# A change to a kernel

A Trainium2 kernel in raw Bass. Each change is traced through the code before it is run; then its result is given, and at the end why.

## The inputs

The reference program's inputs, by name, type and shape:

~~~text
x: float32 [1250, 768]
src: int32 [41250]
dst: int32 [41250]
L0_gnn_W1: float32 [1024, 768]
L0_gnn_att_src1: float32 [8, 128]
L0_gnn_att_dst1: float32 [8, 128]
L0_gnn_b1: float32 [1024]
L0_gnn_W2: float32 [768, 1024]
L0_gnn_att_src2: float32 [1, 768]
L0_gnn_att_dst2: float32 [1, 768]
L0_gnn_b2: float32 [768]
L0_ffn_phi: float32 [4, 1024, 768]
L0_ffn_w1: float32 [4, 768, 384]
L0_ffn_b1: float32 [4, 384]
L0_ffn_w2: float32 [4, 384, 768]
L0_ffn_b2: float32 [4, 768]
~~~

## The kernel

This version passes the check below. Parts that the changes do not touch are left out, as marked.

~~~python
import itertools
import math
import numpy as np
import concourse.bass as bass
from concourse import mybir
F32 = mybir.dt.float32
F16 = mybir.dt.float16
I32 = mybir.dt.int32
ALU = mybir.AluOpType
ACT = mybir.ActivationFunctionType
AX_X = mybir.AxisListType.X
ds = bass.ds
P = 128
N = 1250
NT = -(-N // P)
NP = NT * P
# ... lines 17 to 20 left out
D = 768
KD = D // P
HEADS = 8
C1 = HEADS * P
KC = C1 // P
EXPERTS = 4
SLOTS = 1024
HID = 384
KH = HID // P
ST = EXPERTS * SLOTS // P
STE = SLOTS // P
HALF = N // 2
BANK = 512
CHUNKS = ((0, 512), (512, 512), (1024, N - 1024))
# ... lines 35 to 51 left out
FIRST_HALF = 640
# ... lines 53 to 58 left out
S_NORM = 256.0
S_WEIGHT = 1024.0
S_ACT = 32.0
S_PROB = 4096.0
S_COMB = 1.0
S_TURN = 64.0
def at_least(eng, sem, value):
    if not isinstance(value, int) or value > 0:
        eng.wait_ge(sem, value)
def split_product(eng, out, lhs, rhs, first, last):
    (lh, ll), (rh, rl) = lhs, rhs
    eng.matmul(out, lh, rh, start=first, stop=False, skip_group_check=True)
    eng.matmul(out, lh, rl, start=False, stop=False, skip_group_check=True)
    return eng.matmul(out, ll, rh, start=False, stop=last, skip_group_check=True)
# ... lines 73 to 83 left out
        self.nc, self.at = nc, -(-nc.sbuf_base // 64) * 64
# ... lines 85 to 92 left out
def build(nc, x, edges, w1t, att1, gb1, w2t, att2, gb2, phi, fw1, fb1, fw2, fb2, out):
    mem = Memory(nc)
    taken = []
    def sem(name):
        taken.append(nc.alloc_semaphore(name=name))
        return taken[-1]
# ... lines 99 to 103 left out
    const = constants(nc, mem, sem)
    scratch = {
        "a1": nc.dram_tensor("a1_rows", [HEADS * NT, P], F32).ap(),
        "inv": nc.dram_tensor("inv_rows", [HEADS * len(DST_CHUNKS), BANK], F32).ap(),
        "a2": nc.dram_tensor("a2_rows", [2, NP], F32).ap(),
        "row_max": nc.dram_tensor("row_max_rows", [NT, P], F32).ap(),
        "logits": nc.dram_tensor("logits_t", [ST, P, N], F32).ap(),
        "x1": nc.dram_tensor("x1", [NP, D], F32).ap(),
    }
    v2 = [mem(f"v2_{q}", [P, KC, 2], F16) for q in ("hi", "lo")]
    base = mem.at
    xw_both = mem("xw", [P, NT, 2, EXPERTS * HID], F16)
    after_xw = mem.at
    mem.at = after_xw - NT * NP * 4
    ln_c = mem("ln_c", [P, NT, NP], F32)
    assert mem.at == after_xw
    mem.at = base
    pn = mem("pn", [P, 2, 2, NP], F16)
    assert mem.at <= after_xw - NT * NP * 4
    mem.at = after_xw - NT * NP * 4
    pt = mem("pt", [P, NT, 2, NT, P], F16)
    assert mem.at == after_xw
    h1 = mem("h1", [P, HEADS, 2, NP], F16)
    after_h1 = mem.at
    mem.at = after_xw + 2 * NP * 2
# ... lines 129 to 132 left out
    temps = mem.at
    early = Memory(nc)
    early.at = base
    mem.at = temps
    in_s, in_bias = sem("in_s"), sem("in_bias")
    first_stage(nc, mem, early, sem, const, x, edges, w1t, att1, w2t, att2, gb1, h, nad1, scratch["a1"], s_row1,
                in_s, bias_col, in_bias, v2, ln_c)
    assert early.at <= after_xw
    mem.at = temps
    attend_heads(nc, mem, sem, const, ln_c, h, h1, nad1, s_row1, in_s, bias_col, in_bias, scratch["a1"],
                 scratch["inv"])
    new_part()
    mem.at = after_xw
    x2t = [mem(f"x2t_{q}", [P, KD, NP], F16) for q in ("hi", "lo")]
    temps = mem.at
    xw = [xw_both[:, :, half, :] for half in range(2)]
    h1t = [h1[:, :, half, :] for half in range(2)]
# ... lines 150 to 158 stand in the diff
    hid = [mem("hid_hi", [P, ST, HID + 2], F16), mem("hid_lo", [P, ST, HID], F16)]
    end_hid = mem.at
    slots_top = mem("slots_top", [P, NP], F32)
    after_top = mem.at
    mem.at = base
    comb = mem("comb", [P, EXPERTS * KH, 2, NP], F16)
    end_comb = mem.at
    assert end_comb == after_xw
    logits_in = mem("logits_in", [P, STE // 2, 2, FIRST_HALF], F32)
    after_logits = mem.at
    assert after_logits <= temps
# ... lines 170 to 176 stand in the diff
    rows = mem("rows", [P, NT // 2, KH, 2, P], F16)
    after_rows = mem.at
    mem.at = after_logits
    wf2 = [mem(f"wf2_{k}", [P, D], F32) for k in range((end_running - mem.at) // (D * 4))]
    assert mem.at <= end_running
    in_w2 = sem("in_expert_w2")
    late_at = (nc.sbuf_usable_end - (EXPERTS * KH - len(wf2)) * D * 4) // 64 * 64
    mem.at = late_at - EARLY_WEIGHTS * 2 * D * 2
    early_wt = [[mem(f"wt2_{k}_{q}", [P, D], F16) for q in ("hi", "lo")] for k in range(EARLY_WEIGHTS)]
    mem.at = end_running
    wt2 = early_wt + [[mem(f"wt2_{k}_{q}", [P, D], F16) for q in ("hi", "lo")]
                      for k in range(EARLY_WEIGHTS, EXPERTS * KH)]
    assert mem.at <= end_hid
    mem.at = after_rows
    wf2, made = combine(nc, mem, sem, slots_top, hid, comb, sums, rows, wt2, logits_in, scratch["logits"], wf2,
                        late_at, fw2, in_w2, in_logits, last)
    mem.at = before_rows
    y = mem("y", [P, 2, D], F32)
    assert mem.at <= after_rows
    mem.at = after_rows
    expert_outputs(nc, mem, sem, comb, sums, rows, y, made, wf2, wt2, in_w2, fb2, scratch["x1"], out, const["ident"])
    assert mem.at <= late_at
def constants(nc, mem, sem):
    ident = mem("ident", [P, P], F32)
    picks = mem("picks", [P, EXPERTS, EXPERTS], F32)
# ... lines 202 to 208 left out
    with nc.Block() as block:
        @block.gpsimd
        def _(eng):
# ... lines 212 to 221 left out
            eng.affine_select(out=ident[:, :], in_=ident[:, :], compare_op=ALU.not_equal, fill=1.0,
                              base=0, pattern=[[-1, P]], channel_multiplier=1).then_inc(made, 1)
# ... lines 224 to 228 left out
def first_stage(nc, mem, early, sem, const, rows, edges, w1t, att1, w2t, att2, bias, h, nad, a_rows, s_row, in_s,
                bias_col, in_bias, v2, ln_c):
    XS, XT, RING, PIECE = 4, 3, 3, 6
# ... lines 232 to 234 left out
    MOST = NT * -(-ET // GROUP)
# ... lines 236 to 243 left out
    early.at = early_at
    attb = early("attb", [P, 2, D], F32)
    w2f = early("w2f", [P, D], F32)
    early.at = early_end
# ... lines 248 to 250 left out
    mem.at = wt_at
# ... lines 252 to 255 left out
    mem.at = after_wt - PIECE * HALF_PADDED * 2 // 32 * 32
# ... lines 257 to 259 left out
    mem.at = after_rows
    number = mem("number", [P, 3, N], F32)
    after_one = mem.at
    mem.at = after_wt
# ... lines 264 to 266 left out
    mem.at = after_one
# ... lines 268 to 286 left out
    mem.at = at_tiles
    minus_dst = mem("minus_dst", [P, ETP], F32)
    assert mem.at <= after_tiles
    mem.at = after_tiles
# ... lines 291 to 299 left out
    in_x, in_w1, in_att, in_attb, in_w2f = (
        [sem(f"fs_in_x{i}") for i in range(XS)], [sem(f"fs_in_w1_{i}") for i in range(KD)], sem("fs_in_att"),
        sem("fs_in_attb"), sem("fs_in_w2"))
    stats_ready, mean_ready, dev_ready, rstd_ready, normed_ready = (
# ... lines 304 to 322 left out
    with nc.psum_tensor("fs", [P, 8, BANK], F32) as banks, nc.Block() as block:
        x_out = banks[:, 0:2, :].rearrange("p b n -> p (b n)")
# ... lines 325 to 330 left out
        def spans(eng, shifts):
            eng.wait_ge(bounds_ready, 2)
            first = 0
            for j in range(NT):
                last = eng.value_load(bounds[0:1, 0, j:j + 1], min_val=1, max_val=MOST)
# ... lines 336 to 349 left out
        def _(eng):
            def load_x(t):
                if t >= XS:
                    eng.wait_ge(normed_ready, t - XS + 1)
# ... lines 354 to 406 left out
        def _(eng):
# ... lines 408 to 516 left out
            def logits():
# ... lines 518 to 615 left out
        def _(eng):
# ... lines 617 to 637 left out
            def log(j, g):
# ... lines 639 to 641 left out
                eng.activation(lns[:, j % 2, :], number[:, j % 3, :], ACT.Ln, bias=const["none"][:, 0:1],
                               scale=2.0).then_inc(ln_ready, 1)
# ... lines 644 to 692 left out
        def _(eng):
            zeros = const["zeros"]
            def turn_x(t):
# ... lines 696 to 698 left out
                for k in range(KD):
                    mm = eng.transpose(x_out[:, k * P:(k + 1) * P], normed[:, t % 2, k * P:(k + 1) * P],
                                       const["ident"][:, :])
                mm.then_inc(x_turned, 1)
            def product(t):
# ... lines 704 to 707 left out
                for k in range(KD):
                    if t == 0:
                        eng.wait_ge(wt_lo, k + 1)
                    for c in range(2):
                        cols = slice(c * BANK, (c + 1) * BANK)
                        mm = split_product(eng, h_out(t)[:, cols], [q[:, t % XT, k, :] for q in xt],
# ... lines 714 to 734 left out
            def open_counts(g, stop):
                for a, n in CHUNKS_HALF:
                    mm = eng.matmul(counts(g)[:, a:a + n], minus_level[:, :], level[:, 0:n],
# ... lines 738 to 742 left out
            for j, first, last, _ in spans(eng, False):
# ... lines 744 to 747 left out
                with eng.Fori(first, last) as g:
                    eng.wait_ge(bank_read, g + 1)
                    open_counts(g, False)
                    for b in range(PIECES):
                        for i in range(PIECE):
# ... lines 753 to 758 left out
                            for a, n in CHUNKS_HALF:
                                mm = eng.matmul(counts(g)[:, a:a + n], one_dst[:, place(b, i), :],
# ... lines 761 to 767 left out
def attend_heads(nc, mem, sem, const, ln_c, h, h1, nad, s_row, in_s, bias_col, in_bias, a_rows, inv_rows):
    STEPS = HEADS * NT
    RING = 3
    base = mem("base", [P, 2, NP], F32)
    q = mem("q", [P, RING, NP], F32)
    pt = mem("pt", [P, NT, NT, P], F32)
    top, neg_top, den, scaled, factor = (
        mem(n, [P, STEPS], F32) for n in ("top", "neg_top", "den", "scaled", "factor"))
# ... lines 776 to 804 left out
    with (
        nc.psum_tensor("at_r", [P, 3 * BANK], F32) as rp,
        nc.psum_tensor("at_t", [P, 3 * BANK], F32) as tp,
        nc.psum_tensor("at_o", [P, 2, BANK], F32) as op,
        nc.Block() as block,
    ):
# ... lines 811 to 837 left out
        def _(eng):
            eng.memset(q[:, :, N:NP], 0.0).then_inc(pads, 1)
# ... lines 840 to 847 left out
        def _(eng):
            def relu(k):
# ... lines 850 to 853 left out
                eng.activation(rp[:, 0:N], s_row[:, head % 2, 0:N], ACT.Relu, bias=nad[:, k:k + 1],
                               scale=-0.8).then_inc(relu_ready, 1)
# ... lines 856 to 867 left out
            eng.activation(bias_act[:, :], bias_col[:, :], ACT.Copy, scale=S_ACT).then_inc(bias_ready, 1)
            relu(0)
            for k in range(STEPS + NT):
                if k + 1 < STEPS:
                    relu(k + 1)
                if k < STEPS:
                    eng.wait_ge(neg_ready, k + 1)
                    eng.activation(q[:, k % RING, 0:N], q[:, k % RING, 0:N], ACT.Exp,
                                   bias=neg_top[:, k:k + 1], accum_out=den[:, k:k + 1]).then_inc(p_ready, 1)
                if 1 <= k <= STEPS:
                    eng.wait_ge(p_turned, 3 * k)
                    eng.activation(pt[:, (k - 1) % NT, 2 * BANK // P:NT, :].rearrange("p t n -> p (t n)"),
                                   tp[:, 2 * BANK:NP], ACT.Copy).then_inc(read_top, 1)
                if k in chunk_ends:
                    add_tiny(chunk_ends[k])
                if k == STEPS:
# ... lines 884 to 886 left out
                    eng.activation(inv[:, LAST % 2, 0:n * P], tp[:, 0:n * P], ACT.Copy).then_inc(inv_read, 1)
# ... lines 888 to 890 left out
        def _(eng):
            eng.wait_ge(pads, 1)
            eng.wait_ge(bias_ready, 1)
            def logits(k):
# ... lines 895 to 903 left out
            def read_turned(k):
                for b, read in enumerate((read_low, read_mid)):
                    eng.wait_ge(p_turned, 3 * k + b + 1)
                    eng.tensor_copy(pt[:, k % NT, b * (BANK // P):(b + 1) * (BANK // P), :]
                                    .rearrange("p t n -> p (t n)"),
                                    tp[:, b * BANK:(b + 1) * BANK]).then_inc(read, 1)
# ... lines 910 to 926 left out
            def low(g):
                head, a, n = chunk_tiles(g)
                eng.wait_ge(h1_hi, g + 1)
                eng.tensor_tensor(h1[:, head, 1, a * P:(a + n) * P], op[:, g % 2, 0:n * P],
                                  h1[:, head, 0, a * P:(a + n) * P], ALU.subtract).then_inc(h1_lo, 1)
# ... lines 932 to 950 left out
        def _(eng):
            for k in range(STEPS + NT):
                if k < STEPS:
                    eng.wait_ge(p_ready, k + 1)
                    for b, read in enumerate((read_low, read_mid, read_top)):
                        if k >= 1:
                            eng.wait_ge(read, k)
                        for t in range(b * (BANK // P), min((b + 1) * (BANK // P), NT)):
                            mm = eng.transpose(tp[:, t * P:(t + 1) * P], q[:, k % RING, t * P:(t + 1) * P],
                                               const["ident"][:, :])
                        mm.then_inc(p_turned, 1)
                if k == STEPS + 1:
# ... lines 963 to 965 left out
                    for i in range(n):
                        mm = eng.matmul(tp[:, i * P:(i + 1) * P], const["ones"][:, :], spread[:, i * P:(i + 1) * P],
                                        start=True, stop=True)
                    mm.then_inc(inv_turned, 1)
                for g, first, units in slices(k):
                    head, a, n = chunk_tiles(g)
                    if first == 0:
                        last = head * NT + a + n
                        for read in (read_low, read_mid, read_top):
                            eng.wait_ge(read, last)
                        if g >= 2:
                            eng.wait_ge(h1_lo, g - 1)
                    for t in range(first, first + units):
                        mm = eng.matmul(op[:, g % 2, 0:n * P], h[:, head, t, :], pt[:, a:a + n, t, :],
                                        start=t == 0, stop=t == NT - 1, skip_group_check=True)
# ... lines 981 to 987 stand in the diff
    THIRDS = ((0, THIRD), (THIRD, THIRD), (2 * THIRD, N - 2 * THIRD))
    Z_BEHIND = {0: 1, 1: 2, 3: 3, 4: 4, 6: 5, 7: 6}
    staged_at = mem.at
    w2f = mem("w2f", [P, RING, D], F32)
    after_staged = mem.at
    mem.at = staged_at
    ew1f = mem("ew1f", [P, 2, W], F32)
    assert mem.at <= after_staged
    mem.at = after_staged
    w2 = [mem(f"w2_{q}", [P, KC, D], F16) for q in ("hi", "lo")]
    s_row = mem("s_row", [P, NP], F32)
    q = mem("q", [P, 2, NP], F32)
    base = mem("base", [P, 2, NP], F32)
    after_soft = mem.at
    mem.at = after_soft - 2 * NP * 4
    ph = [mem(f"ph_{q}", [P, 2, KD, P], F16) for q in ("hi", "lo")]
    phf = mem("phf", [P, 2, KD, P], F32)
    after_phi = mem.at
    mem.at = after_staged
    ew1 = [mem(f"ew1_{q}", [P, KD, W], F16) for q in ("hi", "lo")]
    normed = mem("normed", [P, D], F32)
    assert mem.at <= after_soft
    nn = [half[:, 1, :, :].rearrange("p k n -> p (k n)") for half in ph]
    mem.at = after_soft
    res = mem("res", [P, 2, D], F32)
    bias_all = mem("bias_all", [P, D], F32)
    a_row = base[0:2, 1, :]
    dcol, nad, top, neg_top, den, scaled, factor = (
        mem(n, [P, NT], F32) for n in ("dcol", "nad", "top", "neg_top", "den", "scaled", "factor"))
# ... lines 1017 to 1022 left out
    padded, a_done, a_read, a_kept, in_s, in_d = (
        sem("sl_padded"), sem("sl_a"), sem("sl_a_read"), sem("sl_a_kept"), sem("sl_in_s"), sem("sl_in_d"))
# ... lines 1025 to 1028 left out
    z_done, z_hi, z_lo = sem("sl_z"), sem("sl_z_hi"), sem("sl_z_lo")
    in_ew1, ew1_hi, ew1_lo = [sem(f"sl_in_ew1_{i}") for i in range(2)], sem("sl_ew1_hi"), sem("sl_ew1_lo")
    in_bias, in_x, saved = sem("sl_in_bias"), [sem(f"sl_in_x{i}") for i in range(2)], [
        sem(f"sl_saved{i}") for i in range(2)]
    scaled_ready, factor_ready, biased, out_done, rows_ready = (
        sem("sl_scaled"), sem("sl_factor"), sem("sl_biased"), sem("sl_out"), sem("sl_rows"))
    stats_ready, mean_ready, dev_ready, rstd_ready, normed_ready = (
        sem("sl_stats"), sem("sl_mean"), sem("sl_dev"), sem("sl_rstd"), sem("sl_normed"))
    x2_hi, x2_lo = sem("sl_x2_hi"), sem("sl_x2_lo")
    in_x2 = [sem(f"sl_in_x2_{q}") for q in ("hi", "lo")]
    xw_done, xw_hi, xw_lo = sem("sl_xw"), sem("sl_xw_hi"), sem("sl_xw_lo")
    unturn = 1.0 / (S_ACT * S_TURN)
    to_xw = S_ACT / (S_NORM * S_WEIGHT)
# ... lines 1042 to 1050 stand in the diff
            return z[half][:, t, :].rearrange("p (c n) -> p c n", c=2)
        @block.sync
        def _(eng):
            for k in range(KC):
                if k >= RING:
                    eng.wait_ge(w2_lo, k - RING + 1)
                eng.dma_start(w2f[:, k % RING, :], w2t[k * P:(k + 1) * P, :]).then_inc(in_w2[k % RING], 16)
            eng.wait_ge(a_read, 3)
            eng.wait_ge(padded, 1)
            eng.dma_start(a_rows, a_row).then_inc(a_kept, 16)
            eng.wait_ge(a_kept, 16)
            eng.dma_start(s_row[:, :], a_rows[0:1, :].to_broadcast([P, NP])).then_inc(in_s, 16)
            eng.dma_start(dcol[:, :], a_rows[1, :].rearrange("(t p) -> p t", p=P),
                          allow_slow_non_contiguous=True).then_inc(in_d, 16)
            eng.dma_start(bias_all[:, :], bias.to_broadcast([P, D])).then_inc(in_bias, 16)
            def load_x(j):
                eng.dma_start(res[:, j % 2, :], x_in[j * P:(j + 1) * P, :]).then_inc(in_x[j % 2], 16)
# ... lines 1068 to 1070 left out
            for k in range(KD):
                if k == 2:
                    for j in range(NT):
                        for half, made in enumerate((pn_hi, pn_lo)):
                            eng.wait_ge(made, j + 1)
                            eng.dma_start_transpose(pt[:, j, half, :, :], pn[:, half, j % 2, :])\
                               .then_inc(in_pt[half][j % 2], 16)
                if k >= 2:
                    eng.wait_ge(ew1_lo, k - 1)
                eng.dma_start(ew1f[:, k % 2, :], fw1[:, k, :]).then_inc(in_ew1[k % 2], 16)
            eng.wait_ge(q_ready, NT)
            eng.dma_start(phf[:, 0, :, :], phi[0, :, :, :]).then_inc(in_phi[0], 16)
            for j in range(NT):
                u = j % 2
                eng.wait_ge(rows_ready, j + 1)
                eng.dma_start(x_out[j * P:(j + 1) * P, :], res[:, u, :]).then_inc(saved[u], 16)
                for half, made in enumerate((x2_hi, x2_lo)):
                    eng.wait_ge(made, j + 1)
                    eng.dma_start_transpose(x2t[half][:, :, j * P:(j + 1) * P], nn[half])\
                       .then_inc(in_x2[half], 16)
                if j + 2 < NT:
                    eng.wait_ge(saved[u], 16 * (j // 2 + 1))
                    eng.wait_ge(normed_ready, j + 1)
# ... lines 1094 to 1099 stand in the diff
            for j in range(NT):
                eng.wait_ge(in_s, 16)
                if j >= 2:
                    eng.wait_ge(q_ready, j - 1)
                eng.tensor_tensor(base[:, j % 2, :], s_row[:, :], ln_c[:, j, :], ALU.add)\
                   .then_inc(base_ready, 1)
        @block.scalar
        def _(eng):
            def high_z(t):
                eng.wait_ge(z_done, t + 1)
                eng.activation(z_rows(0, t), z_out(t), ACT.Copy, scale=1.0 / S_WEIGHT).then_inc(z_hi, 1)
            def relu(j):
# ... lines 1112 to 1116 left out
                eng.activation(turned[:, 0:NP], s_row[:, :], ACT.Relu, bias=nad[:, j:j + 1], scale=-0.8)\
                   .then_inc(relu_ready, 1)
            def exponential(j):
                eng.wait_ge(neg_ready, j + 1)
                eng.activation(q[:, j % 2, :], q[:, j % 2, :], ACT.Exp, bias=neg_top[:, j:j + 1],
                               accum_out=den[:, j:j + 1]).then_inc(p_ready, 1)
            def high_p(j):
# ... lines 1124 to 1126 left out
                eng.activation(pn[:, 0, j % 2, :], q[:, j % 2, :], ACT.Copy, scale=S_PROB).then_inc(pn_hi, 1)
# ... lines 1128 to 1148 left out
            def high_ew1(k):
                eng.wait_ge(in_ew1[k % 2], 16 * (k // 2 + 1))
                eng.activation(ew1[0][:, k, :], ew1f[:, k % 2, :], ACT.Copy, scale=S_WEIGHT)\
                   .then_inc(ew1_hi, 1)
            def high_x2(j):
                eng.wait_ge(normed_ready, j + 1)
                if j >= 1:
                    eng.wait_ge(in_x2[0], 16 * j)
                eng.activation(nn[0], normed[:, :], ACT.Copy).then_inc(x2_hi, 1)
            def high_xw(j):
                eng.wait_ge(xw_done, j + 1)
                eng.activation(xw[0][:, j, :], xw_out(j)[:, :], ACT.Copy, scale=to_xw).then_inc(xw_hi, 1)
            for k in range(KD // 2):
                high_ew1(k)
            for j in range(NT):
                if j == 1:
                    high_ew1(3)
                    high_ew1(4)
                if j == 2:
                    high_ew1(5)
                eng.wait_ge(mean_ready, j + 1)
                eng.activation(dev[:, :], mv[:, 1:2], ACT.Sqrt, bias=const["eps"][:, 0:1])\
                   .then_inc(dev_ready, 1)
                high_x2(j)
                if j >= 2:
                    high_xw(j - 2)
# ... lines 1175 to 1180 stand in the diff
            def low_z(t):
                eng.wait_ge(z_hi, t + 1)
                eng.scalar_tensor_tensor(z_rows(1, t), z_out(t), 1.0 / S_WEIGHT, z_rows(0, t),
                                         ALU.mult, ALU.subtract).then_inc(z_lo, 1)
            def logits(j):
                eng.wait_ge(relu_ready, j + 1)
                eng.wait_ge(base_ready, j + 1)
                if j >= 2:
                    eng.wait_ge(pn_lo, j - 1)
                eng.tensor_tensor_reduce(q[:, j % 2, :], turned[:, 0:NP], base[:, j % 2, :], 1.0, -MASK / 2,
# ... lines 1191 to 1194 left out
            def low_p(j):
# ... lines 1196 to 1198 left out
                eng.scalar_tensor_tensor(pn[:, 1, j % 2, :], q[:, j % 2, :], S_PROB, pn[:, 0, j % 2, :],
                                         ALU.mult, ALU.subtract).then_inc(pn_lo, 1)
            for k in range(KC):
                eng.wait_ge(w2_hi, k + 1)
                eng.scalar_tensor_tensor(w2[1][:, k, :], w2f[:, k % RING, :], S_WEIGHT, w2[0][:, k, :],
                                         ALU.mult, ALU.subtract).then_inc(w2_lo, 1)
# ... lines 1205 to 1207 left out
            logits(0)
# ... lines 1209 to 1228 left out
            def low_ew1(k):
                eng.wait_ge(ew1_hi, k + 1)
                eng.scalar_tensor_tensor(ew1[1][:, k, :], ew1f[:, k % 2, :], S_WEIGHT, ew1[0][:, k, :],
                                         ALU.mult, ALU.subtract).then_inc(ew1_lo, 1)
            def low_x2(j):
                eng.wait_ge(x2_hi, j + 1)
                if j >= 1:
                    eng.wait_ge(in_x2[1], 16 * j)
                eng.tensor_tensor(nn[1], normed[:, :], nn[0], ALU.subtract).then_inc(x2_lo, 1)
            def low_xw(j):
                eng.wait_ge(xw_hi, j + 1)
                eng.scalar_tensor_tensor(xw[1][:, j, :], xw_out(j)[:, :], to_xw, xw[0][:, j, :],
                                         ALU.mult, ALU.subtract).then_inc(xw_lo, 1)
            def norm(j):
# ... lines 1243 to 1246 left out
                eng.scalar_tensor_tensor(res[:, u, :], ops[u][:, 0:D], factor[:, j:j + 1], res[:, u, :],
                                         ALU.mult, ALU.add).then_inc(rows_ready, 1)
                eng.wait_ge(rows_ready, j + 1)
# ... lines 1250 to 1257 left out
                eng.tensor_scalar(rstd[:, 1:2], rstd[:, 0:1], S_NORM, None, ALU.mult).then_inc(rstd_ready, 1)
# ... lines 1259 to 1262 left out
                eng.tensor_scalar(normed[:, :], res[:, u, :], mv[:, 0:1], rstd[:, 1:2],
                                  ALU.subtract, ALU.mult).then_inc(normed_ready, 1)
            for k in range(KD // 2):
# ... lines 1266 to 1270 left out
                if j == 2:
                    low_ew1(5)
                norm(j)
                low_x2(j)
                if j >= 2:
                    low_xw(j - 2)
                if 1 <= j < NT - 1:
                    add_bias(j + 1)
            eng.wait_ge(ph_hi, 1)
            eng.scalar_tensor_tensor(ph[1][:, 0, :, :].rearrange("p k n -> p (k n)"),
                                     phf[:, 0, :, :].rearrange("p k n -> p (k n)"), S_WEIGHT,
# ... lines 1282 to 1287 stand in the diff
            def z_half(t, c):
                if t >= 2:
                    eng.wait_ge(z_lo, t - 1)
                for k in range(KC):
                    if t == 0 and c == 0:
                        eng.wait_ge(w2_lo, k + 1)
                    mm = split_product(eng, z_out(t)[:, c, :], [h[:, k, t * P:(t + 1) * P] for h in h1t],
                                       [w[:, k, c * (D // 2):(c + 1) * (D // 2)] for w in w2],
                                       k == 0, k == KC - 1)
                if c == 1:
                    mm.then_inc(z_done, 1)
            for c, (a, n) in enumerate(THIRDS):
                for k in range(KC):
                    mm = split_product(eng, turned3[0:2, c, 0:n], [v[:, k, :] for v in v2],
                                       [h[:, k, a:a + n] for h in h1t], k == 0, k == KC - 1)
            mm.then_inc(a_done, 1)
# ... lines 1304 to 1307 left out
            def attend(j):
                if j >= 2:
                    eng.wait_ge(rows_ready, j - 1)
                for arrived in in_pt:
                    eng.wait_ge(arrived[j % 2], 16 * (j // 2 + 1))
                for t in range(NT):
                    for a, n in WIDTHS:
                        mm = split_product(eng, ops[j % 2][:, a:a + n], [pt[:, j, half, t, :] for half in range(2)],
                                           [half[:, t, a:a + n] for half in z], t == 0, t == NT - 1)
                mm.then_inc(out_done, 1)
# ... lines 1318 to 1327 stand in the diff
                    for c in range(W // BANK):
                        cols = slice(c * BANK, (c + 1) * BANK)
                        mm = split_product(eng, xw_out(j)[:, cols], [h[:, k, j * P:(j + 1) * P] for h in x2t],
                                           [w[:, k, cols] for w in ew1], k == 0, k == KD - 1)
                mm.then_inc(xw_done, 1)
            for j in range(NT):
                attend(j)
                if j >= 2:
# ... lines 1336 to 1344 stand in the diff
    pn = [mem(f"pn_{q}", [P, NP], F16) for q in ("hi", "lo")]
    bias = mem("bias", [P, EXPERTS * HID], F32)
    assert mem.at <= after_phi - 2 * KD * P * (4 + 4)
    mem.at = after_phi
    neg = mem("neg", [P, 2], F32)
    den = mem("den", [P, 4], F32)
    inv = mem("inv", [P, 2], F32)
    g, g1, g2, th = (mem(n, [P, HID], F32) for n in ("g", "g1", "g2", "th"))
# ... lines 1353 to 1359 stand in the diff
    pn_hi, pn_lo = sem("di_pn_hi"), sem("di_pn_lo")
    in_pt = [sem(f"di_in_pt_{q}") for q in ("hi", "lo")]
    pt_hi, pt_lo, h_done, inv_ready, gel, th_ready = (
        sem("di_pt_hi"), sem("di_pt_lo"), sem("di_h"), sem("di_inv"), sem("di_gelu"), sem("di_th"))
    twice, hid_hi, hid_lo = sem("di_twice"), sem("di_hid_hi"), sem("di_hid_lo")
    max_turned, max_col, max_turned2, max_row, row_kept, in_top = (
        sem("di_mt"), sem("di_mc"), sem("di_mt2"), sem("di_mr"), sem("di_row_kept"), sem("di_in_top"))
    top_col = mem("top_col", [P, NT], F32)
# ... lines 1368 to 1378 stand in the diff
            return valid(s) and not (isinstance(s, int) and s == ST - 1)
# ... lines 1380 to 1386 stand in the diff
        def _(eng):
# ... lines 1388 to 1396 stand in the diff
                    eng.wait_ge(lg_ready, s + 1)
                    eng.dma_start(logits[ds(s, 1), :, :], lg[:, u, :]).then_inc(kept[u], 16)
                if here(s):
                    if s == 0:
                        eng.wait_ge(zeroed, 3)
                    at_least(eng, h_done, s)
                    for half, made in enumerate((pn_hi, pn_lo)):
                        eng.wait_ge(made, s + 1)
                        eng.dma_start_transpose(pt[half][:, :, :], pn[half][:, :]).then_inc(in_pt[half], 16)
            for s in range(-1, ST):
                step(s, s % 2)
            eng.wait_ge(l_done, ST)
            for u in range(2):
                eng.wait_ge(kept[u], 16 * (EARLY_LOADS * 2 // 2))
            for i in range(EARLY_LOADS):
                eng.dma_start(logits_in[:, i, :, :], logits[2 * i:2 * i + 2, :, 0:FIRST_HALF]
                              .rearrange("s p n -> p s n")).then_inc(in_logits[i], 16)
            eng.wait_ge(max_row, 1)
            eng.dma_start(max_rows, top_row[:, :]).then_inc(row_kept, 16)
            eng.wait_ge(row_kept, 16)
            eng.dma_start(slots_top[:, :].rearrange("p (t n) -> p t n", t=NT),
                          max_rows.unsqueeze(0).to_broadcast([P, NT, P])).then_inc(in_top, 16)
            for u in range(2):
                eng.wait_ge(kept[u], 16 * (ST // 2))
        @block.gpsimd
        def _(eng):
            eng.memset(p[:, N:NP], 0.0).then_inc(zeroed, 1)
            for half in pn:
                eng.memset(half[:, N:NP], 0.0).then_inc(zeroed, 1)
            eng.memset(running_max[:, :], -3e38).then_inc(max_set, 1)
            eng.wait_ge(max_set, 1)
            eng.memset(hid[0][:, :, HID:HID + 1], 1.0).then_inc(ones_set, 1)
# ... lines 1429 to 1431 left out
        def _(eng):
            def step(s, u):
                w = (u + 1) % 2
                if logits_end(s):
                    eng.wait_ge(turned_ready, 1)
                    eng.wait_ge(h_done, ST - 1)
                    eng.activation(pt[0][:, :, :].rearrange("p t n -> p (t n)"), tp[:, 0:NP],
                                   ACT.Copy, scale=S_PROB).then_inc(pt_hi, 1)
                if more_phi(s):
                    eng.wait_ge(in_phi[w], 16 * ((s + 1 - w) // 2 + 1))
                    at_least(eng, l_done, s)
                    eng.activation(ph[0][:, w, :, :], phf[:, w, :, :], ACT.Copy, scale=S_WEIGHT)\
                       .then_inc(ph_hi, 1)
                if logits_end(s):
                    eng.wait_ge(max_turned2, 1)
                    eng.activation(top_row[:, :], lp[0:NT, NP:NP + P], ACT.Copy, bias=-math.log(S_PROB))\
                       .then_inc(max_row, 1)
                if here(s - 2):
                    eng.wait_ge(gel, 4 * (s - 1))
                    at_least(eng, hid_hi, s - 2)
                    eng.activation(th[:, :], g2[:, :], ACT.Tanh, scale=0.7978845608028654)\
                       .then_inc(th_ready, 1)
                if here(s - 2):
                    eng.wait_ge(twice, s - 1)
                    eng.activation(hid[0][:, ds(s - 2, 1), 0:HID], g1[:, :], ACT.Copy, scale=S_ACT / 2)\
                       .then_inc(hid_hi, 1)
                if valid(s):
                    eng.wait_ge(l_done, s + 1)
                    at_least(eng, max_ready, s - 1)
# ... lines 1461 to 1467 stand in the diff
                    at_least(eng, pn_hi, s)
                    at_least(eng, pn_lo, s)
                    at_least(eng, inv_ready, 2 * (s - 1))
                    eng.activation(p[:, 0:N], lg[:, u, :], ACT.Exp, bias=neg[:, u:u + 1],
                                   accum_out=den[:, u:u + 1]).then_inc(p_ready, 1)
                if here(s):
                    eng.wait_ge(p_ready, s + 1)
                    at_least(eng, in_pt[0], 16 * s)
                    eng.activation(pn[0][:, 0:N], p[:, 0:N], ACT.Copy, scale=S_PROB).then_inc(pn_hi, 1)
            run(eng, step)
        @block.vector
        def _(eng):
            eng.wait_ge(in_bias, 16)
            eng.wait_ge(max_set, 1)
            def step(s, u):
                w = (u + 1) % 2
                if logits_end(s):
                    eng.wait_ge(pt_hi, 1)
                    eng.scalar_tensor_tensor(pt[1][:, :, :].rearrange("p t n -> p (t n)"), tp[:, 0:NP],
                                             S_PROB, pt[0][:, :, :].rearrange("p t n -> p (t n)"),
                                             ALU.mult, ALU.subtract).then_inc(pt_lo, 1)
                if logits_end(s):
                    eng.wait_ge(max_turned, 1)
                    eng.tensor_reduce(top_col[:, :], lp[:, 0:NP].rearrange("p (t n) -> p t n", t=NT),
                                      AX_X, ALU.max).then_inc(max_col, 1)
                if more_phi(s):
                    eng.wait_ge(ph_hi, s + 2)
                    eng.scalar_tensor_tensor(ph[1][:, w, :, :].rearrange("p k n -> p (k n)"),
                                             phf[:, w, :, :].rearrange("p k n -> p (k n)"), S_WEIGHT,
                                             ph[0][:, w, :, :].rearrange("p k n -> p (k n)"),
                                             ALU.mult, ALU.subtract).then_inc(ph_lo, 1)
# ... lines 1499 to 1514 left out
                if here(s - 2):
# ... lines 1516 to 1519 left out
                    eng.wait_ge(hid_hi, k + 1)
                    eng.scalar_tensor_tensor(hid[1][:, ds(k, 1), :], g1[:, :], S_ACT / 2,
                                             hid[0][:, ds(k, 1), 0:HID], ALU.mult, ALU.subtract)\
                       .then_inc(hid_lo, 1)
                if valid(s):
                    eng.wait_ge(lg_ready, s + 1)
                    at_least(eng, neg_ready, s - 1)
                    eng.tensor_reduce(top[:, u:u + 1], lg[:, u, :], AX_X, ALU.max).then_inc(top_ready, 1)
                    eng.wait_ge(top_ready, s + 1)
                    at_least(eng, p_ready, s - 1)
                    eng.tensor_scalar(neg[:, u:u + 1], top[:, u:u + 1], -1.0, None, ALU.mult)\
                       .then_inc(neg_ready, 1)
                    at_least(eng, max_ready, s)
                    eng.tensor_tensor(running_max[:, 0:N], running_max[:, 0:N], lg[:, u, :],
                                      ALU.max).then_inc(max_ready, 1)
                if valid(s):
                    eng.wait_ge(p_ready, s + 1)
                    at_least(eng, gel, 4 * (s - 1))
# ... lines 1538 to 1541 left out
                if here(s):
                    eng.wait_ge(pn_hi, s + 1)
                    at_least(eng, in_pt[1], 16 * s)
                    eng.scalar_tensor_tensor(pn[1][:, 0:N], p[:, 0:N], S_PROB, pn[0][:, 0:N],
                                             ALU.mult, ALU.subtract).then_inc(pn_lo, 1)
            run(eng, step)
            eng.wait_ge(max_ready, ST)
            eng.wait_ge(hid_lo, ST - 1)
            eng.wait_ge(gel, 4 * (ST - 1) + 1)
        @block.tensor
# ... lines 1552 to 1563 stand in the diff
                if logits_end(s):
                    eng.wait_ge(zeroed, 3)
                    eng.wait_ge(p_ready, ST)
                    for t in range(NT):
                        mm = eng.transpose(tp[:, t * P:(t + 1) * P], p[:, t * P:(t + 1) * P],
                                           const["ident"][:, :])
                    mm.then_inc(turned_ready, 1)
                if logits_end(s):
                    eng.wait_ge(max_ready, ST)
                    eng.wait_ge(lg_ready, ST)
                    for t in range(NT):
                        mm = eng.transpose(lp[:, t * P:(t + 1) * P], running_max[:, t * P:(t + 1) * P],
                                           const["ident"][:, :])
                    mm.then_inc(max_turned, 1)
                if valid(s - 1):
                    expert = (s - 1) // STE
                    if logits_end(s):
                        eng.wait_ge(pt_lo, 1)
                    else:
                        for arrived in in_pt:
                            eng.wait_ge(arrived, 16 * s)
                    at_least(eng, gel, 4 * (s - 3) + 1)
                    for t in range(NT):
                        if logits_end(s) and t == NT // 2:
                            eng.wait_ge(max_col, 1)
                            eng.transpose(lp[0:NT, NP:NP + P], top_col[:, :], const["ident"][:, :])\
                               .then_inc(max_turned2, 1)
                        mm = split_product(eng, hp[:, w, 0:HID], [q[:, t, :] for q in pt],
                                           [q[:, t, ds(expert * HID, HID)] for q in xw],
                                           t == 0, t == NT - 1)
                    mm.then_inc(h_done, 1)
# ... lines 1595 to 1597 left out
def combine(nc, mem, sem, top, hid, comb, sums, rows, wt, lt, logits, wf, late_at, fw2, in_w, in_l, last):
# ... lines 1599 to 1602 left out
    RING = 8
# ... lines 1604 to 1606 left out
    mem.at = late_at
    wf = wf + [mem(f"wf2_{k}", [P, D], F32) for k in range(len(wf), EXPERTS * KH)]
    g, g1, g2, th = (last[n] for n in ("g", "g1", "g2", "th"))
    gel, th_ready, twice, hid_hi, hid_lo = (last[n] for n in ("gel", "th_ready", "twice", "hid_hi", "hid_lo"))
# ... lines 1611 to 1616 left out
    def part(G):
        half, expert = divmod(G, EXPERTS)
# ... lines 1619 to 1639 left out
    with nc.psum_tensor("co_c", [P, RING, BANK], F32) as cp, nc.Block() as block:
        @block.sync
        def _(eng):
# ... lines 1643 to 1657 left out
            for G in range(GROUPS):
# ... lines 1659 to 1662 left out
                if G == 2:
                    eng.wait_ge(hid_lo, ST)
# ... lines 1665 to 1670 left out
        def _(eng):
            def step(G, i):
# ... lines 1673 to 1680 left out
                eng.activation(ps[0][:, u, :, 0:w], p[:, u, :, 0:w], ACT.Copy).then_inc(hi_ready, 1)
                if G == 0 and i == 2:
                    eng.wait_ge(gel, 4 * ST)
                    eng.activation(th[:, :], g2[:, :], ACT.Tanh, scale=0.7978845608028654).then_inc(th_ready, 1)
                if G == 0 and i == 3:
                    eng.wait_ge(twice, ST)
                    eng.activation(hid[0][:, ST - 1, 0:HID], g1[:, :], ACT.Copy, scale=S_ACT / 2).then_inc(hid_hi, 1)
            def evict(G, t):
# ... lines 1689 to 1693 left out
                eng.activation(sums[:, a // P + t, expert:expert + 1], cp[:, m % RING, HID:HID + 1], ACT.Copy,
                               scale=S_COMB / S_PROB).then_inc(sum_read, 1)
                eng.activation(rows[:, t, :, 0, :], cp[:, m % RING, 0:HID].rearrange("p (k n) -> p k n", k=KH), ACT.Copy,
                               scale=unscale).then_inc(c_hi, 1)
            def first_weights():
                eng.wait_ge(in_w, 16 * EXPERTS * KH)
                for k in range(EARLY_WEIGHTS):
                    eng.activation(wt[k][0][:, :], wf[k][:, :], ACT.Copy, scale=S_WEIGHT).then_inc(wt_hi, 1)
            walk(step, evict, first_weights)
        @block.vector
        def _(eng):
            def subtract(G, i):
# ... lines 1706 to 1733 left out
            def evict(G, t):
# ... lines 1735 to 1738 left out
                eng.scalar_tensor_tensor(rows[:, t, :, 1, :],
                                         cp[:, m % RING, 0:HID].rearrange("p (k n) -> p k n", k=KH), unscale,
                                         rows[:, t, :, 0, :], ALU.mult, ALU.subtract).then_inc(c_lo, 1)
# ... lines 1742 to 1765 left out
        def _(eng):
            for G in range(GROUPS):
# ... lines 1768 to 1770 left out
                for i in range(STEPS):
                    eng.wait_ge(lo_ready, STEPS * G + i + 1)
                    for t in range(TILES):
# ... lines 1774 to 1778 left out
                        for s in range(2):
# ... lines 1780 to 1786 left out
                            mm = eng.matmul(cp[:, bank, 0:HID + 1], low, hid[0][:, slot, 0:HID + 1],
# ... lines 1788 to 1793 left out
def expert_outputs(nc, mem, sem, comb, sums, rows, y, made, wf, wt, in_w, fb2, x1, out, ident):
    K = EXPERTS * KH
    G = D // 2
    R = EXPERTS
# ... lines 1798 to 1805 left out
    turned, small_hi, small_lo = sem("eo_turned"), sem("eo_small_hi"), sem("eo_small_lo")
# ... lines 1807 to 1809 left out
    with (
        nc.psum_tensor("eo_y", [P, 2, 2 * BANK], F32) as yp,
        nc.psum_tensor("eo_s", [P, 3 * BANK], F32) as tp,
        nc.Block() as block,
    ):
        def banks(u):
# ... lines 1816 to 1878 left out
        def _(eng):
            for arrived in in_comb:
                eng.wait_ge(arrived, 16 * EXPERTS)
            def tile(t, u):
# ... lines 1883 to 1886 left out
                for k in range(K):
                    if isinstance(t, int) and t == 0 and k == EARLY_WEIGHTS:
                        eng.wait_ge(sum_read, EXPERTS * NT)
                        for j in range(NT):
                            mm = eng.transpose(tp[0:R, j * P:(j + 1) * P], sums[:, j, :], ident[:, :])
# ... lines 1892 to 1900 left out
                for c in range(2):
                    last = split_product(eng, yp[:, u, c * BANK:c * BANK + G],
# ... lines 1903 to 1906 left out
def kernel(**inputs):
# ... lines 1908 to 1918 left out
    phi = given["ffn_phi"].reshape(ST, P, KD, P).transpose(0, 3, 2, 1)
# ... lines 1920 to 1935 left out
~~~

## The check

Each version is built for the chip and then run in the instruction-level simulator with its race detector on. The run must end, and the outputs must be finite and agree with the reference within bounds. A version can fail by a data race, a semaphore race, a deadlock, NaN or inf, wrong values, a read of memory that it has not written, or a refusal by the build. The simulator fills memory that was never written with NaN and refuses most reads of bytes that still belong to an earlier tile.

## Change 1, to the kernel above

~~~diff
--- before.py
+++ after.py
@@ -150,9 +150,9 @@
     mem.at = after_h1
     z = [mem(f"z_{q}", [P, NT, D], F16) for q in ("hi", "lo")]
     in_phi = [sem(f"in_phi{i}") for i in range(2)]
-    ph_hi, ph_lo = sem("ph_hi"), sem("ph_lo")
+    ph_hi, ph_lo, l_done = sem("ph_hi"), sem("ph_lo"), sem("l_done")
     phf, ph, after_phi = second_layer(nc, mem, sem, const, ln_c, pn, pt, h1t, z, v2, x2t, xw, w2t, fw1, gb2, x,
-                                      scratch["a2"], scratch["x1"], phi, in_phi, ph_hi, ph_lo)
+                                      scratch["a2"], scratch["x1"], phi, in_phi, ph_hi, ph_lo, l_done)
     mem.at = temps
     running_max = mem("running_max", [P, NP], F32)
     end_running = mem.at
@@ -170,7 +170,7 @@
     in_logits = [sem(f"co_in{i}") for i in range(STE // 2)]
     mem.at = after_top
     last = dispatch(nc, mem, sem, const, x2t, xw, phi, fb1, running_max, hid, scratch["logits"], slots_top,
-                    scratch["row_max"], phf, ph, after_phi, in_phi, ph_hi, ph_lo, logits_in, in_logits)
+                    scratch["row_max"], phf, ph, after_phi, in_phi, ph_hi, ph_lo, l_done, logits_in, in_logits)
     mem.at = after_top
     sums = mem("sums", [P, NT, EXPERTS], F32)
     before_rows = mem.at
@@ -981,7 +981,7 @@
                     if first + units == NT:
                         mm.then_inc(out_done, 1)
 def second_layer(nc, mem, sem, const, ln_c, pn, pt, h1t, z, v2, x2t, xw, w2t, fw1, bias, x_in, a_rows, x_out, phi,
-                 in_phi, ph_hi, ph_lo):
+                 in_phi, ph_hi, ph_lo, l_done):
     RING = 4
     W = EXPERTS * HID
     WIDTHS = ((0, BANK), (BANK, D - BANK))
@@ -1042,9 +1042,10 @@
     with nc.psum_tensor("sl_a", [P, 3, BANK], F32) as turned3, \
             nc.psum_tensor("sl_b", [P, 5, BANK], F32) as five, nc.Block() as block:
         turned = turned3[:, :, :].rearrange("p b n -> p (b n)")
+        first_logits = five[:, 0:3, :].rearrange("p b n -> p (b n)")
         ops = [five[:, 2 * u:2 * u + 2, :].rearrange("p b n -> p (b n)") for u in range(2)]
         def xw_out(j):
-            return turned if j < NT - 1 else five[:, 0:3, :].rearrange("p b n -> p (b n)")
+            return first_logits if j == NT - 2 else turned
         def z_out(t):
             return five[:, 2 * (t % 2):2 * (t % 2) + 2, 0:D // 2]
         def z_rows(half, t):
@@ -1094,6 +1095,8 @@
                     load_x(j + 2)
             for u in range(2):
                 eng.wait_ge(saved[u], 16 * (NT // 2))
+            eng.wait_ge(normed_ready, NT)
+            eng.dma_start(phf[:, 1, :, :], phi[1, :, :, :]).then_inc(in_phi[1], 16)
         @block.gpsimd
         def _(eng):
             eng.memset(base[0:2, 1, N:NP], 0.0).then_inc(padded, 1)
@@ -1175,6 +1178,10 @@
             eng.wait_ge(in_phi[0], 16)
             eng.activation(ph[0][:, 0, :, :], phf[:, 0, :, :], ACT.Copy, scale=S_WEIGHT).then_inc(ph_hi, 1)
             high_xw(NT - 2)
+            eng.wait_ge(in_phi[1], 16)
+            for arrived in in_x2:
+                eng.wait_ge(arrived, 16 * NT)
+            eng.activation(ph[0][:, 1, :, :], phf[:, 1, :, :], ACT.Copy, scale=S_WEIGHT).then_inc(ph_hi, 1)
             high_xw(NT - 1)
         @block.vector
         def _(eng):
@@ -1282,6 +1289,11 @@
                                      ph[0][:, 0, :, :].rearrange("p k n -> p (k n)"),
                                      ALU.mult, ALU.subtract).then_inc(ph_lo, 1)
             low_xw(NT - 2)
+            eng.wait_ge(ph_hi, 2)
+            eng.scalar_tensor_tensor(ph[1][:, 1, :, :].rearrange("p k n -> p (k n)"),
+                                     phf[:, 1, :, :].rearrange("p k n -> p (k n)"), S_WEIGHT,
+                                     ph[0][:, 1, :, :].rearrange("p k n -> p (k n)"),
+                                     ALU.mult, ALU.subtract).then_inc(ph_lo, 1)
             low_xw(NT - 1)
         @block.tensor
         def _(eng):
@@ -1318,10 +1330,12 @@
             def inputs(j):
                 for arrived in in_x2:
                     eng.wait_ge(arrived, 16 * (j + 1))
-                if 1 <= j < NT - 1:
+                if 1 <= j < NT - 2:
                     eng.wait_ge(xw_lo, j)
+                if j == NT - 2:
+                    eng.wait_ge(rows_ready, NT)
                 if j == NT - 1:
-                    eng.wait_ge(rows_ready, NT)
+                    eng.wait_ge(xw_lo, NT - 2)
                 for k in range(KD):
                     if j == 0:
                         eng.wait_ge(ew1_lo, k + 1)
@@ -1336,9 +1350,16 @@
                     inputs(j - 2)
             inputs(NT - 2)
             inputs(NT - 1)
+            eng.wait_ge(ph_lo, 1)
+            eng.wait_ge(xw_lo, NT - 1)
+            for k in range(KD):
+                for a, n in CHUNKS:
+                    mm = split_product(eng, first_logits[:, a:a + n], [half[:, 0, k, :] for half in ph],
+                                       [half[:, k, a:a + n] for half in x2t], k == 0, k == KD - 1)
+            mm.then_inc(l_done, 1)
     return phf, ph, after_phi
 def dispatch(nc, mem, sem, const, x2t, xw, phi, fb1, running_max, hid, logits, slots_top, max_rows,
-             phf, ph, after_phi, in_phi, ph_hi, ph_lo, logits_in, in_logits):
+             phf, ph, after_phi, in_phi, ph_hi, ph_lo, l_done, logits_in, in_logits):
     lg = mem("lg", [P, 2, N], F32)
     p = mem("p", [P, NP], F32)
     pt = [mem(f"pt_{q}", [P, NT, P], F16) for q in ("hi", "lo")]
@@ -1353,7 +1374,7 @@
     kept = [sem(f"di_kept{i}") for i in range(2)]
     in_bias, zeroed, max_set, max_ready = (
         sem("di_in_bias"), sem("di_zeroed"), sem("di_max_set"), sem("di_max"))
-    l_done, lg_ready = sem("di_l"), sem("di_lg")
+    lg_ready = sem("di_lg")
     top_ready, neg_ready, p_ready, turned_ready = (
         sem("di_top"), sem("di_neg"), sem("di_p"), sem("di_turned"))
     ones_set = sem("di_ones_set")
@@ -1368,11 +1389,13 @@
     top_row = mem("top_row", [NT, P], F32)
     top = mem("top", [P, 2], F32)
     with (
-        nc.psum_tensor("di_l", [P, 3 * BANK], F32) as lp,
-        nc.psum_tensor("di_t", [P, 3 * BANK], F32) as tp,
+        nc.psum_tensor("di_l1", [P, 3 * BANK], F32) as odd,
+        nc.psum_tensor("di_l0", [P, 3 * BANK], F32) as even,
         nc.psum_tensor("di_h", [P, 2, BANK], F32) as hp,
         nc.Block() as block,
     ):
+        lps = [even, odd]
+        tp, lp = even, odd
         def valid(s):
             return not isinstance(s, int) or 0 <= s < ST
         def here(s):
@@ -1380,7 +1403,7 @@
         def run(eng, step):
             rolled(eng, step, -1, 3, ST - 1, ST + 2)
         def more_phi(s):
-            return valid(s + 1) and not (isinstance(s, int) and s < 0)
+            return valid(s + 1) and not (isinstance(s, int) and s < 1)
         def logits_end(s):
             return isinstance(s, int) and s == ST
         @block.sync
@@ -1388,9 +1411,7 @@
             eng.dma_start(bias[:, :], fb1.to_broadcast([P, EXPERTS * HID])).then_inc(in_bias, 16)
             def step(s, u):
                 w = (u + 1) % 2
-                if s == -1:
-                    eng.dma_start(phf[:, 1, :, :], phi[1, :, :, :]).then_inc(in_phi[1], 16)
-                elif valid(s + 2):
+                if valid(s + 2) and s != -1:
                     eng.wait_ge(ph_lo, s + 1)
                     eng.dma_start(phf[:, u, :, :], phi[ds(s + 2, 1), :, :, :]).then_inc(in_phi[u], 16)
                 if valid(s):
@@ -1461,7 +1482,7 @@
                     at_least(eng, top_ready, s - 1)
                     at_least(eng, p_ready, s - 1)
                     at_least(eng, kept[u], 16 * ((s - u) // 2))
-                    eng.activation(lg[:, u, :], lp[:, 0:N], ACT.Copy, scale=1.0 / (S_NORM * S_WEIGHT))\
+                    eng.activation(lg[:, u, :], lps[u][:, 0:N], ACT.Copy, scale=1.0 / (S_NORM * S_WEIGHT))\
                        .then_inc(lg_ready, 1)
                 if valid(s):
                     eng.wait_ge(neg_ready, s + 1)
@@ -1552,12 +1573,12 @@
         def _(eng):
             def step(s, u):
                 w = (u + 1) % 2
-                if valid(s):
+                if valid(s) and not (isinstance(s, int) and s == 0):
                     eng.wait_ge(ph_lo, s + 1)
-                    at_least(eng, lg_ready, s)
+                    at_least(eng, lg_ready, s - 1)
                     for k in range(KD):
                         for a, n in CHUNKS:
-                            mm = split_product(eng, lp[:, a:a + n], [q[:, u, k, :] for q in ph],
+                            mm = split_product(eng, lps[u][:, a:a + n], [q[:, u, k, :] for q in ph],
                                                [q[:, k, a:a + n] for q in x2t],
                                                k == 0, k == KD - 1)
                     mm.then_inc(l_done, 1)
~~~

### Trace

1. Diff, in order.
 - The caller creates `l_done` and passes it to `second_layer` and `dispatch`.
 - `first_logits` names `five[:, 0:3]`. `xw_out(8)` moves there and `xw_out(9)` moves to `turned`.
 - Sync loads `phf[:, 1]` at the end of the second layer.
 - Scalar and vector build `ph[0/1][:, 1]` there, between `xw` tiles 8 and 9.
 - `inputs` changes its waits, and tensor adds the product for slot 0.
 - `dispatch` drops its own `l_done`. It allocates `odd` and `even` with `lps = [even, odd]`, and aliases `tp` to even and `lp` to odd.
 - `more_phi` starts at s = 1. The sync load at s = -1 goes. The scalar logits read uses `lps[u]`. The tensor engine skips slot 0 and waits `lg_ready` for s - 1.

2. PSUM placement. In `second_layer`, `sl_a` takes three banks (0-2) and `sl_b` five (3-7), so `first_logits` is banks 3-5. In `dispatch`, `di_l1` takes 0-2, `di_l0` 3-5 and `di_h` 6-7. Slot 0 has u = 0, so scalar reads `even`, banks 3-5, the banks the earlier block wrote. The declaration order (odd first) gives this match.

3. Tail of `inputs`, NT = 10.
 - `inputs(7)` writes `turned` after `xw_lo` 7.
 - `inputs(8)` writes banks 3-5. These held `ops[0]` (3-4) and half of `ops[1]` (5-6). Could `norm(9)` still read them? `rows_ready` 10 sits on the instruction reading `ops[u]` for row 9, and tensor waits for it.
 - `inputs(9)` writes `turned` and waits `xw_lo` 8, which is tile 7's low read. Its high read precedes that through `xw_hi`.
 - The slot 0 product overwrites tile 8's banks and waits `xw_lo` 9, the low read of tile 8.
 - Concurrent reads of tile 8 fall in 3-5 while `inputs(9)` writes 0-2. Reads of tile 9 fall in 0-2 while the product writes 3-5. The Trainium skill's PSUM page makes the collision unit a bank and quadrant; different banks are clean.

4. Bytes of `phf[:, 1]`. `ph` starts at after_soft - 10240. Two halves of 3072 take 6144, and `phf` takes 6144, so after_phi = after_soft + 2048. `phf[:, 1]` covers after_soft - 1024 to after_soft + 2048. The first 1024 bytes are old `base[:, 1]`, and the rest is the start of `res[:, 0]`.
 - `base`: sync already waited `q_ready` 10, after the last softmax reads.
 - `res[:, 0]`: last row is j = 8. Its store is covered by `saved[0]` >= 80, and its vector read into `normed` by `normed_ready` 10. Row 9 uses `res[:, 1]`, from after_soft + 3072. The last `load_x` into u = 0 is for row 8. The overlap closes.

5. Bytes of `ph[:, 1]`, which are `nn`. The final writers and readers are `high_x2(9)`, `low_x2(9)` and two transposes. Scalar waits both `in_x2` at 160 before writing. `in_x2[1]` at 160 follows `x2_lo` 10, so vector's read of `nn[0]` is also over. Vector writes `ph[1][:, 1]` after `ph_hi` 2, which inherits these waits. Each transpose increment is one at a time, because the next `x2_hi` or `x2_lo` waits 16*j, so full counts are exact.

6. Can the tail deadlock?
 - Sync: the row 9 transposes need `x2_hi` and `x2_lo` 10. Then come the saves, then `phf[:, 1]`.
 - Scalar: `high_xw(7)`, `ph_hi` 1, `high_xw(8)` on `xw_done` 9, `in_phi[1]` 16, `in_x2` 160, `ph_hi` 2, `high_xw(9)`.
 - Vector: `low_xw(7)`, `ph_lo` 1, `low_xw(8)`, `ph_hi` 2, `ph_lo` 2, `low_xw(9)`.
 - Tensor: `rows_ready` 10, then `xw_lo` 8, then `ph_lo` 1 and `xw_lo` 9.
 Nothing before `low_xw(8)` waits on the product or on slot 1's phi, so no cycle.

7. Does moving the `xw` stores hurt `pt`, which overlays them? Tile 8 occupies offsets 49152-55296 and tile 9 occupies 55296-61440; `pt` rows 7 to 9 lie there. Both products follow `attend(9)` on tensor, which completes matmuls in program order by the Trainium skill's TensorE page, so `xw_done` covers the reads.

8. Does the slot 0 product have its inputs? `ph_lo` 1 gives both halves of `ph[:, 0]`. `inputs(9)` already waited `in_x2` 160, so `x2t` is whole up to column 1280. Chunks (0,512), (512,512), (1024,226) each stay in one bank, with start at k = 0.

9. Handover to `dispatch`, first trips. On entry: in_phi = 16, 16; ph_hi 2, ph_lo 2, l_done 1. No `new_part()` stands between the calls.
 - s = 0: sync waits `ph_lo` 1 and loads slot 2 into `phf[:, 0]`, bringing `in_phi[0]` to 32. Tensor skips the logits. Scalar passes `l_done` 1 and reads even.
 - s = 1: tensor waits `ph_lo` 2 and fills odd. Scalar waits in_phi[0] >= 16*(2//2+1) = 32 and l_done 1, then raises `ph_hi` to 3; vector waits s + 2 = 3.
 - s = 2: tensor waits `ph_lo` 3 and `lg_ready` 1, so slot 0 has left even.
 - s = 17: tensor needs `lg_ready` 16, slots 0-15; odd last held 15. Scalar's write of slot 18's `ph[:, 0]` waits `l_done` 17, slots 0-16.
 The removed s = -1 load is replaced by the one in step 4. The loop variable's `s != -1` mirrors the former `s == -1`.

10. Last trips, ST = 32. Slot 31 is odd and gives `l_done` 32, matching the sync wait. At s = 32, transposes of `p` go into `tp` = even. Slot 30's read preceded `p_ready` 32 through scalar's order and the reductions. `lp` = odd waits `lg_ready` 32 before the maximum is transposed. `top_col` goes to columns 1280-1407 of odd after `max_col`, and scalar's `top_row` read waits `max_turned2`. `pt` conversions touch even only. Each user finds its banks free.

11. Remaining left-out vector lines in dispatch (1499-1514, 1516-1519 and 1538-1541) are unchanged, and the diff renames no buffer in them.

12. Forecast: the riskiest new access is the early load of `phf[:, 1]` over `res[:, 0]`, closed by `saved[0]` >= 80 and `eng.wait_ge(normed_ready, NT)`. The second is the reuse of banks 3-5, closed by `rows_ready` NT and `xw_lo` NT - 1. Counts, parities and banks agree across the two blocks, so the version is expected to pass.

Verdict before the run: it passes the check (chance of passing: 90 in 100).

### Result

The version read memory that it had not written, or went out of bounds.

~~~text
RuntimeError: Attempt to read data for psum tensor di_l0 (id: 8) accessed memory that's potentially conflicting with
  - sl_b (line 1043, 
~~~

## Trying a fix

The message, cut after `sl_b (line 1043,`, says a read through `di_l0` met bytes that still belong to `sl_b`. Slot 0's product is written by `second_layer` through `first_logits`, a view of `sl_b` over banks 3-5. `dispatch` allocates `di_l0` on the same banks and, with the changed `if valid(s) and not (isinstance(s, int) and s == 0)`, writes nothing there before scalar's `lps[u][:, 0:N]` at s = 0. Step 2 matched only the addresses; equal banks do not carry contents from one tensor to another. The repair here lets writer and reader use one tensor, alive across both calls and released before `combine` takes its eight banks. Allocating all eight banks in the caller keeps the placement exactly. `phf` and `ph` are already handed over as the same tensors.

~~~diff
--- before.py
+++ after.py
@@ -152,24 +152,26 @@
     in_phi = [sem(f"in_phi{i}") for i in range(2)]
     ph_hi, ph_lo, l_done = sem("ph_hi"), sem("ph_lo"), sem("l_done")
-    phf, ph, after_phi = second_layer(nc, mem, sem, const, ln_c, pn, pt, h1t, z, v2, x2t, xw, w2t, fw1, gb2, x,
-                                      scratch["a2"], scratch["x1"], phi, in_phi, ph_hi, ph_lo, l_done)
-    mem.at = temps
-    running_max = mem("running_max", [P, NP], F32)
-    end_running = mem.at
-    hid = [mem("hid_hi", [P, ST, HID + 2], F16), mem("hid_lo", [P, ST, HID], F16)]
-    end_hid = mem.at
-    slots_top = mem("slots_top", [P, NP], F32)
-    after_top = mem.at
-    mem.at = base
-    comb = mem("comb", [P, EXPERTS * KH, 2, NP], F16)
-    end_comb = mem.at
-    assert end_comb == after_xw
-    logits_in = mem("logits_in", [P, STE // 2, 2, FIRST_HALF], F32)
-    after_logits = mem.at
-    assert after_logits <= temps
-    in_logits = [sem(f"co_in{i}") for i in range(STE // 2)]
-    mem.at = after_top
-    last = dispatch(nc, mem, sem, const, x2t, xw, phi, fb1, running_max, hid, scratch["logits"], slots_top,
-                    scratch["row_max"], phf, ph, after_phi, in_phi, ph_hi, ph_lo, l_done, logits_in, in_logits)
+    with nc.psum_tensor("sl_di", [P, 8, BANK], F32) as psum:
+        phf, ph, after_phi = second_layer(nc, mem, sem, const, ln_c, pn, pt, h1t, z, v2, x2t, xw, w2t, fw1, gb2, x,
+                                          scratch["a2"], scratch["x1"], phi, in_phi, ph_hi, ph_lo, l_done, psum)
+        mem.at = temps
+        running_max = mem("running_max", [P, NP], F32)
+        end_running = mem.at
+        hid = [mem("hid_hi", [P, ST, HID + 2], F16), mem("hid_lo", [P, ST, HID], F16)]
+        end_hid = mem.at
+        slots_top = mem("slots_top", [P, NP], F32)
+        after_top = mem.at
+        mem.at = base
+        comb = mem("comb", [P, EXPERTS * KH, 2, NP], F16)
+        end_comb = mem.at
+        assert end_comb == after_xw
+        logits_in = mem("logits_in", [P, STE // 2, 2, FIRST_HALF], F32)
+        after_logits = mem.at
+        assert after_logits <= temps
+        in_logits = [sem(f"co_in{i}") for i in range(STE // 2)]
+        mem.at = after_top
+        last = dispatch(nc, mem, sem, const, x2t, xw, phi, fb1, running_max, hid, scratch["logits"], slots_top,
+                        scratch["row_max"], phf, ph, after_phi, in_phi, ph_hi, ph_lo, l_done, logits_in, in_logits,
+                        psum)
     mem.at = after_top
     sums = mem("sums", [P, NT, EXPERTS], F32)
@@ -982,5 +984,5 @@
                         mm.then_inc(out_done, 1)
 def second_layer(nc, mem, sem, const, ln_c, pn, pt, h1t, z, v2, x2t, xw, w2t, fw1, bias, x_in, a_rows, x_out, phi,
-                 in_phi, ph_hi, ph_lo, l_done):
+                 in_phi, ph_hi, ph_lo, l_done, psum):
     RING = 4
     W = EXPERTS * HID
@@ -1040,6 +1042,6 @@
     unturn = 1.0 / (S_ACT * S_TURN)
     to_xw = S_ACT / (S_NORM * S_WEIGHT)
-    with nc.psum_tensor("sl_a", [P, 3, BANK], F32) as turned3, \
-            nc.psum_tensor("sl_b", [P, 5, BANK], F32) as five, nc.Block() as block:
+    turned3, five = psum[:, 0:3, :], psum[:, 3:8, :]
+    with nc.Block() as block:
         turned = turned3[:, :, :].rearrange("p b n -> p (b n)")
         first_logits = five[:, 0:3, :].rearrange("p b n -> p (b n)")
@@ -1360,5 +1362,5 @@
     return phf, ph, after_phi
 def dispatch(nc, mem, sem, const, x2t, xw, phi, fb1, running_max, hid, logits, slots_top, max_rows,
-             phf, ph, after_phi, in_phi, ph_hi, ph_lo, l_done, logits_in, in_logits):
+             phf, ph, after_phi, in_phi, ph_hi, ph_lo, l_done, logits_in, in_logits, psum):
     lg = mem("lg", [P, 2, N], F32)
     p = mem("p", [P, NP], F32)
@@ -1389,10 +1391,7 @@
     top_row = mem("top_row", [NT, P], F32)
     top = mem("top", [P, 2], F32)
-    with (
-        nc.psum_tensor("di_l1", [P, 3 * BANK], F32) as odd,
-        nc.psum_tensor("di_l0", [P, 3 * BANK], F32) as even,
-        nc.psum_tensor("di_h", [P, 2, BANK], F32) as hp,
-        nc.Block() as block,
-    ):
+    odd, even = [psum[:, b:b + 3, :].rearrange("p b n -> p (b n)") for b in (0, 3)]
+    hp = psum[:, 6:8, :]
+    with nc.Block() as block:
         lps = [even, odd]
         tp, lp = even, odd
~~~

Slot 0 is now written and read through `psum`, at banks 3-5 in both calls, so no second tensor claims those bytes. Banks 0-2 and 6-7 keep their places, and the tensor ends before `combine`. No wait or count changes. The remaining risks are a left-out line that uses one of the replaced tensors in a way a view does not allow, and a fault in the later trips that this early refusal hid. Chance of passing: 86 in 100.

The patched version passed the check.

The run confirms that one tensor, alive across both calls, removes the refusal and that no later trip hid another fault in the simulator; the patched version was not run on a chip. Banks, instructions, waits and counts are unchanged, so the patch only quiets the ownership check while the program does the same as before. It takes back no part of the change. The try's words that equal banks do not carry contents from one tensor to another hold for the simulator's ownership only: in a physical bank the data stay until something overwrites them. The hunks were tested together only.

## Why change 1 failed

The deciding rule is the check's own: it refuses most reads of bytes that still belong to an earlier tile. Before the change, `dispatch` computed slot 0 itself, so its matmuls wrote `lp` before scalar's `lp[:, 0:N]`. The PSUM page of the Trainium skill ties data to physical banks, and scalar waits `l_done` 1. A chip would likely read the right logits; the failing version was not run on one.

The trace in hindsight. Step 2 stopped short at "Slot 0 has u = 0, so scalar reads `even`, banks 3-5, the banks the earlier block wrote." The banks are right, but the step took equal addresses to suffice for the check. Step 9 repeated the miss with "Scalar passes `l_done` 1 and reads even", checking the semaphore but not who wrote `di_l0` under that name. The two `with` headers, the tensor engine's `s == 0` exclusion and the check's ownership sentence showed it before the run.

Step 3 places `ops[1]` correctly, and step 8 is right that each chunk stays in one bank. Step 12 named bank reuse as a risk and closed it by order alone, so its conclusion that the version would pass the check was false. The order did hold: the patched version passed with the same waits and counts.

To carry over. When data are written in one tensor's scope and read in the next, in PSUM or in SBUF, check that both go through one live tensor; matching addresses and a correct semaphore do not satisfy this simulator's ownership check.
